# A change to a kernel

A Trainium2 kernel in raw Bass. Each change is traced through the code before it is run; then its result is given, and at the end why.

## The inputs

From the reference program:

~~~python
kernel_name = 'mk_adj_resnorm_d2_adj_r2_f394a6'
~~~

The reference program's inputs, by name, type and shape:

~~~text
x: float32 [8, 1024, 256]
adj: int32 [8, 1024, 1024]
L0_gnn_W: float32 [256, 256]
L0_gnn_b: float32 [256]
L0_gnn_attn: float32 [256, 256]
L1_gnn_attn_w: float32 [3, 512]
L1_gnn_attn_b: float32 [3]
L1_gnn_W1: float32 [3, 256, 1024]
L1_gnn_b1: float32 [3, 1024]
L1_gnn_W2: float32 [3, 1024, 256]
L1_gnn_b2: float32 [3, 256]
L1_gnn_g1: float32 [3, 256]
L1_gnn_beta1: float32 [3, 256]
L1_gnn_g2: float32 [3, 256]
L1_gnn_beta2: float32 [3, 256]
~~~

## The kernel

This version passes the check below. Parts that the changes do not touch are left out, as marked.

~~~python
from contextlib import ExitStack
import concourse.bass as bass
from concourse import mybir
P = 128
F32 = mybir.dt.float32
F32R = mybir.dt.float32r
BF16 = mybir.dt.bfloat16
I32 = mybir.dt.int32
ALU = mybir.AluOpType
ACT = mybir.ActivationFunctionType
KILO = 1024
MASKED = -1.0e30
# ... lines 13 to 15 left out
BANK = 512
# ... lines 17 to 20 left out
VS = 3
EARLY = 6
def shapes(x, w1):
    B, N, D = x.shape
    F = w1.shape[2]
# ... lines 26 to 32 left out
    for sem, value in waits:
# ... lines 34 to 40 left out
class Memory:
    ALIGN = 32
    def __init__(self, nc, ctx, x, w1):
        B, N, D, _, NT, KD, _ = shapes(x, w1)
# ... lines 45 to 51 left out
        first = -(-nc.sbuf_base // self.ALIGN) * self.ALIGN
        ctx.enter_context(nc.sbuf_tensor("arena", [P, (total + self.ALIGN) // 4], F32))
# ... lines 54 to 58 left out
        self.ident = self.place("ident", [P, P])
        self.A = ctx.enter_context(nc.psum_tensor("A", [P, BANK // P, BANK], F32))
        self.PT = ctx.enter_context(nc.psum_tensor("PT", [P, N], F32))
        self.Y = ctx.enter_context(nc.psum_tensor("Y", [P, BANK // P, D], F32))
        self.G = [self.PT[:, i * BANK:(i + 1) * BANK] for i in range(2)]
# ... lines 64 to 80 left out
def first_stage(nc, ctx, mem, x, adj, W, bias, attn, aw0, x1_dram, mask_dram, w1, s_next_x):
    B, N, D, _, NT, KD, _ = shapes(x, w1)
# ... lines 83 to 85 left out
    TC = BANK // P
# ... lines 87 to 91 left out
    def sb(name, shape, dt=F32, on="always"):
        return mem.place("a_" + name, shape, dt, on)
    def sem(name):
        return ctx.enter_context(nc.semaphore("a_" + name))
    ident = mem.ident
# ... lines 97 to 103 left out
    mv = sb("mv", [P, 2, 2])
    ve = sb("ve", [P, 2])
    rstd = sb("rstd", [P, 2])
    half = sb("half", [P, 1])
    eps = sb("eps", [P, 1])
# ... lines 109 to 128 left out
    xo = sb("xo", [P, 2, D], F32, "rows at work")
    aw = sb("aw", [P, 2, D], F32, "rows at work")
    prod = sb("prod", [P, 2, D], F32, "rows at work")
    S = [mem.A[:, 2 * i:2 * i + 2, :].rearrange("p a n -> p (a n)") for i in range(2)]
    PT = mem.PT
    O, J = (mem.Y[:, 2 * i:2 * i + 2, :].rearrange("p a d -> p (a d)") for i in range(2))
    s_id = sem("ident")
    s_idr = sem("ident_copies")
    s_half = sem("half")
# ... lines 138 to 271 left out
    def scalar(act, beside):
# ... lines 273 to 277 left out
        def proj_hi(b, par, p):
            part, c, k = p // (NC * KD), p % (NC * KD) // KD, p % KD
            act.wait_ge(s_mm, PJ * b + p + 1)
            src = bank(b, p)[:, :]
# ... lines 282 to 337 left out
    def vector(dve, beside):
# ... lines 339 to 347 left out
        def proj_lo(b, par, p):
            part, c, k = p // (NC * KD), p % (NC * KD) // KD, p % KD
            dve.wait_ge(s_phi, PJ * b + p + 1)
            src = bank(b, p)[:, :]
# ... lines 352 to 480 left out
    def tensor(pe, beside, line_copied):
# ... lines 482 to 490 left out
        def project(b, par, p, start):
# ... lines 492 to 499 left out
            if part == 0:
                for q in range(TC):
                    mm = pe.transpose(out[:, q * P:(q + 1) * P], xs[:, TC * c + q, k * P:(k + 1) * P], ident[:, :])
            elif part in (1, 2):
                src, w = (xT, wT) if part == 1 else (hT[par], at)
                pe.wait_ge(s_plo, PJ * b + NC * KD * (part - 1) + KD * (c + 1))
                cs, os = slice(c * BANK, (c + 1) * BANK), slice(k * P, (k + 1) * P)
                for i in range(KD):
                    mm = split_product(pe, out[:, :], (w[0][:, i, os], w[1][:, i, os]),
                                       (src[0][:, i, cs], src[1][:, i, cs]), i == 0, i == KD - 1)
            else:
                g = p % (NC * KD)
                for q in range(2):
                    ts = slice((2 * g + q) * P, (2 * g + q + 1) * P)
                    for i in range(KD):
                        o = out[:, q * D + i * P:q * D + (i + 1) * P]
                        pe.matmul(o, hT[par][0][:, i, ts], ident_r[:, :], start=True, stop=False)
                        mm = pe.matmul(o, hT[par][1][:, i, ts], ident_r[:, :], start=False, stop=True)
            mm.then_inc(s_mm, 1)
        def scores(b, par, j, start):
# ... lines 520 to 524 left out
            ts = slice(j * P, (j + 1) * P)
            for c in range(NC):
                cs = slice(c * BANK, (c + 1) * BANK)
                for k in range(KD):
                    mm = split_product(pe, S[j % 2][:, cs], (haT[par][0][:, k, ts], haT[par][1][:, k, ts]),
                                       (hT[par][0][:, k, cs], hT[par][1][:, k, cs]), k == 0, k == KD - 1)
            mm.then_inc(s_s, 1)
        def transpose_probs(b, j, start):
# ... lines 533 to 535 left out
            for g in range(2):
                if not start:
                    pe.wait_ge(s_tlo, 2 * n - 1 + g)
                for q in range(TC):
                    js = slice((TC * g + q) * P, (TC * g + q + 1) * P)
                    mm = pe.transpose(PT[:, js], t[j % 2][:, js], ident[:, :])
                mm.then_inc(s_tr, 1)
        def values(b, par, k, start):
# ... lines 544 to 553 left out
            for j in range(NT):
# ... lines 555 to 557 left out
                mm = pe.matmul(out[:, 0:D], hi[:, js], hn[par][1][:, j, :], start=False, stop=(j == NT - 1))
# ... lines 559 to 586 left out
def layer_buffers(nc, ctx, mem, x, w1, s_rows):
    B, N, D, F, NT, KD, KF = shapes(x, w1)
    L = Layers()
    def sb(name, shape, dt=F32, on="always"):
        return mem.place(name, shape, dt, on)
    def sem(name):
        return ctx.enter_context(nc.semaphore(name))
    LAYERS = w1.shape[0]
    DE = D + 2
    TC = BANK // P
    L.ident = mem.ident
    L.uv = mem.uv
    L.x = mem.x_rows
    L.A, L.G, L.Y, L.lines = mem.A, mem.G, mem.Y, mem.PT
    L.half = sb("half", [P, TC])
    L.minus = sb("minus", [P, TC])
    L.eps = sb("eps", [P, TC])
    L.ab = sb("ab", [P, LAYERS])
    L.ub = sb("ub", [P, 2, NT])
    L.vcol = sb("vcol", [P, NT])
    L.v8 = sb("v8", [P, VS, NT])
    L.v2 = sb("v2", [P, VS, NT])
    L.top = sb("top", [P, 2, NT])
    L.z = sb("z", [P, NT])
    L.small = sb("small", [P, 2, NT])
    L.m = sb("m", [P, NT])
    L.rcol = sb("rcol", [P, 2, NT])
    L.line = sb("line", [2 * NT, P])
    L.spare = sb("spare", [P, N], BF16)
    L.mask = [sb("mask0", [P, N], BF16)]
    mem.again("spare")
    L.early = sb("early", [P, TC, D])
    L.vrow = [sb("vrow0", [P, N], F32, "raw weights")]
    L.vrow.append(sb("vrow1", [P, N], F32, "xs"))
    L.mask += [sb(f"mask{i}", [P, N], BF16, "xs") for i in (1, 2)]
    L.t = sb("t", [P, NT, BANK], F32, "xT")
    L.rrow = sb("rrow", [P, 2, 2, BANK], F32, "weights")
    later = "adjacency and odd values"
    L.x_hi = [sb("x_hi0", [P, NT, DE], F32R, "even batch"), sb("x_hi1", [P, NT, DE], F32R, later)]
    L.x_lo = [sb("x_lo0", [P, NT, D], F32R, "even batch"), sb("x_lo1", [P, NT, D], F32R, later)]
    L.maskT = sb("maskT", [P, NT, BANK], BF16, "even batch")
    L.w = [sb(f"w{f}", [P, 4, D], F32R, "even batch" if f < EARLY else later) for f in range(KF)]
    L.x1 = sb("x1", [P, TC, D], F32, later)
    L.aw = sb("aw", [P, 2, D], F32, later)
    L.b1 = sb("b1", [P, LAYERS, KF], F32, later)
    L.b1_less = sb("b1_less", [P, LAYERS, KF], F32, later)
    L.g1 = sb("g1", [P, LAYERS, KD], F32, later)
    L.be1 = sb("be1", [P, LAYERS, KD], F32, later)
    L.b2 = sb("b2", [P, LAYERS, KD], F32, later)
    L.b2_parts = sb("b2_parts", [P, LAYERS, KD, 2], F32R, later)
    L.shift = sb("shift", [P, LAYERS, KD], F32, later)
    L.rinv = sb("rinv", [P, TC], F32, later)
    L.st = sb("st", [P, TC, 6], F32, later)
    L.mv = sb("mv", [P, TC, 2], F32, later)
    L.ve = sb("ve", [P, TC], F32, later)
    L.rstd = sb("rstd", [P, TC], F32, later)
    L.nm = sb("nm", [P, TC], F32, later)
    L.nmr = sb("nmr", [P, TC], F32, later)
    L.st2 = sb("st2", [P, TC, 6], F32, later)
    L.mv2 = sb("mv2", [P, TC, 2], F32, later)
    L.ve2 = sb("ve2", [P, TC], F32, later)
# ... lines 648 to 653 stand in the diff
    L.h_hi = sb("h_hi", [P, KD, BANK], F32R, "rows at work")
    L.h_lo = sb("h_lo", [P, KD, BANK], F32R, "rows at work")
    L.g = sb("g", [P, 2, BANK], F32, "probabilities transposed")
    L.g_hi = sb("g_hi", [P, G_RING, BANK], F32R, "probabilities transposed")
    L.g_lo = sb("g_lo", [P, G_RING, BANK], F32R, "probabilities transposed")
    L.xo = [sb("xo0", [P, TC, D], F32, "probabilities"), sb("xo1", [P, TC, D], F32, "odd keys")]
    L.prod = sb("prod", [P, 2, D], F32, "probabilities")
    L.g2 = sb("g2", [P, D], F32, "probabilities")
    L.be2 = sb("be2", [P, D], F32, "probabilities")
    L.s_consts = sem("consts")
    L.s_ones = sem("ones")
    L.s_columns = sem("columns")
    L.s_ab_in = sem("ab_in")
    L.s_b2 = sem("b2_parts")
    L.s_fold = sem("b2_folded")
    L.s_b1 = sem("b1_less")
    L.s_g2_in = sem("g2_in")
    L.s_aw_in = sem("aw_in")
    L.s_raw_in = sem("raw_in")
    L.s_raw_hi = sem("raw_hi")
    L.s_raw_lo = sem("raw_lo")
    L.s_split_out = sem("split_out")
    L.s_split_in = sem("split_in")
    L.s_x_hi = sem("x_hi")
    L.s_x_lo = sem("x_lo")
    L.s_vprep = sem("vprep")
    L.s_vlineT = sem("vlineT")
    L.s_vline = sem("vline")
    L.s_vline_out = sem("vline_out")
    L.s_vrow_in = [sem(f"vrow_in{i}") for i in range(2)]
    L.s_top = sem("top")
    L.s_cols = sem("cols")
    L.s_rlineT = sem("rlineT")
    L.s_rline = sem("rline")
    L.s_rline_out = sem("rline_out")
    L.s_rrow_in = [sem(f"rrow_in{i}") for i in range(2)]
    L.s_t = sem("t")
    L.s_tm = [sem(f"tm{i}") for i in range(4)]
    L.s_exp = sem("exp")
    L.s_lo = sem("lo")
    L.s_agg = sem("agg")
    L.s_rinv = sem("rinv")
    L.s_u = sem("u")
    L.s_st = sem("st")
    L.s_mv = sem("mv")
    L.s_rs = sem("rs")
    L.s_n1 = sem("n1")
    L.s_hT = sem("hT")
    L.s_h = sem("h")
    L.s_h_lo = sem("h_lo")
    L.s_ffn1 = sem("ffn1")
    L.s_gelu = sem("gelu")
    L.s_g_lo = sem("g_lo")
    L.s_ffn2 = sem("ffn2")
    L.s_st2 = sem("st2")
    L.s_mv2 = sem("mv2")
    L.s_rs2 = sem("rs2")
    L.s_n2 = sem("n2")
    L.s_scaled = sem("scaled")
# ... lines 713 to 719 stand in the diff
    L.s_x_in = s_rows
    L.s_mask = [sem(f"mask_in{i}") for i in range(MASKS)]
    L.s_maskT = [sem(f"maskT_in{i}") for i in range(2)]
    L.s_maskT_out = [sem(f"maskT_out{i}") for i in range(2)]
# ... lines 724 to 730 left out
def graph_layers(nc, L, stage, x, rows, out, mask, turned, split, vline, rline, par):
    attn_w, attn_b, W1, b1, W2, b2, g1, be1, g2, be2 = par
    B, N, D, F, NT, KD, KF = shapes(x, W1)
    LAYERS = W1.shape[0]
    DE, TC = D + 2, BANK // P
    NCH = N // BANK
    C = B * NCH
    K = LAYERS * C
    NB = LAYERS * B
    HALF = NT // 2
    COLS = 7 * NCH
# ... lines 742 to 747 left out
    FIRST = 2 * NT
# ... lines 749 to 755 left out
    def layer_of(k):
        return k // C
    def new_layer(k):
        return k % C == 0
# ... lines 760 to 763 left out
    def split_at(k):
        f = k % C - 4
        return [f] if layer_of(k) < LAYERS - 1 and 0 <= f < KF else []
# ... lines 767 to 770 left out
    def tops_of(k):
        first = TC * k + FIRST - 1
        return [r for r in range(max(first, FIRST), first + TC) if r < NT * NB]
    def sync(sp):
# ... lines 775 to 845 left out
        def load_raw(layer, f):
            n = KF * layer + f
            if n > 0:
                sp.wait_ge(L.s_split_out, 16 * n)
            raw_weights(layer, f, L.x1 if layer > 0 else L.early, L.s_raw_in)
# ... lines 851 to 853 left out
        def load_split(layer, f):
            if f == 0:
                sp.wait_ge(L.s_split_out, 16 * KF * (layer + 1))
            if layer > 0:
                sp.wait_ge(L.s_ffn2, KF * (C * layer - 1) + f + 1)
# ... lines 859 to 863 left out
        def load_norm2(layer):
            if layer == 0:
                sp.wait_ge(stage.s_tr, 2 * SLOTS)
            else:
                sp.wait_ge(L.s_scaled, 2 * C * layer)
            sp.dma_start(L.g2[:, :], g2[layer].partition_broadcast(P)).then_inc(L.s_g2_in, 16)
            sp.dma_start(L.be2[:, :], be2[layer].partition_broadcast(P)).then_inc(L.s_g2_in, 16)
        def load_attention(layer):
            if layer > 1:
                sp.wait_ge(L.s_uv, 2 * TC * C * (layer - 1))
# ... lines 874 to 889 stand in the diff
        def columns():
            sp.wait_ge(stage.s_pv, SLOTS)
            with nc.allow_non_contiguous_dma("columns of the layers' vectors"):
                for dst, src in ((L.b1, b1), (L.g1, g1), (L.be1, be1), (L.b2, b2)):
                    for layer in range(LAYERS):
                        sp.dma_start(dst[:, layer, :], src[layer].rearrange("(k p) -> p k", p=P)).then_inc(L.s_columns, 16)
# ... lines 896 to 934 left out
        def rest():
# ... lines 936 to 939 left out
            for f in range(EARLY, KF):
                load_split(0, f)
            sp.wait_ge(L.s_tm[3], 32)
            load_norm2(0)
            load_attention(1)
            follow()
        def follow():
            for k in range(K + 2):
                tops = tops_of(k)
                if k % 2 == 0 and k < K - 2:
                    load_x(k // 2 + 1)
                if k == 0:
                    load_r(2)
# ... lines 953 to 964 stand in the diff
                if arriving:
                    for f in range(3):
                        load_split(arriving, f)
                if k >= 2 and layer_of(k - 2) < LAYERS - 1:
                    store(k - 2)
                if k + 2 < K:
# ... lines 971 to 975 left out
                for f in split_at(k):
                    store_split(layer_of(k) + 1, f)
                if arriving:
                    for f in range(3, KF - 3):
# ... lines 980 to 984 left out
                if arriving:
                    load_split(arriving, KF - 3)
# ... lines 987 to 1003 stand in the diff
            pool.memset(L.x_hi[i][:, :, D:D + 1].bitcast(F32), 1.0).then_inc(L.s_ones, 1)
            pool.memset(L.x_hi[i][:, :, D + 1:DE].bitcast(F32), 0.0).then_inc(L.s_ones, 1)
        def v_prepare(n):
            slot = NCH * n % C
            both = L.uv[:, slot:slot + NCH, :, :]
            if n >= B:
                pool.wait_ge(L.s_uv, 2 * TC * (NCH * n + NCH - C))
# ... lines 1011 to 1019 left out
            pool.tensor_scalar(L.ub[:, n % 2, :].rearrange("p (c t) -> p c t", c=NCH), both[:, :, 0, :],
                               L.ab[:, n // B:n // B + 1], None, ALU.add).then_inc(L.s_vprep, 1)
# ... lines 1022 to 1027 left out
        def row_columns(n, part):
            done = COLS * n + COLS // NCH * part
# ... lines 1030 to 1044 left out
            pool.tensor_tensor(L.rcol[:, 0, cs], L.ub[:, n % 2, cs], L.m[:, cs], ALU.subtract).then_inc(L.s_cols, 1)
            pool.tensor_tensor(L.rcol[:, 1, cs], L.small[:, 1, cs], L.m[:, cs], ALU.subtract).then_inc(L.s_cols, 1)
        def deviation1(k):
# ... lines 1048 to 1050 left out
            pool.tensor_tensor(L.ve[:, :], L.mv[:, :, 1], L.eps[:, :], ALU.add).then_inc(L.s_rs, 1)
            pool.wait_ge(L.s_rs, 4 * k + 1)
            pool.tensor_tensor(L.rstd[:, :], L.ve[:, :], L.half[:, :], ALU.pow).then_inc(L.s_rs, 1)
            pool.tensor_tensor(L.nm[:, :], L.mv[:, :, 0], L.minus[:, :], ALU.mult).then_inc(L.s_rs, 1)
            pool.wait_ge(L.s_rs, 4 * k + 3)
            pool.tensor_tensor(L.nmr[:, :], L.nm[:, :], L.rstd[:, :], ALU.mult).then_inc(L.s_rs, 1)
        def deviation2(m):
            if m >= 1:
                pool.wait_ge(L.s_n2, TC * m)
            pool.wait_ge(L.s_mv2, TC * (m + 1))
            pool.tensor_tensor(L.ve2[:, :], L.mv2[:, :, 1], L.eps[:, :], ALU.add).then_inc(L.s_rs2, 1)
            pool.wait_ge(L.s_rs2, 4 * m + 1)
            pool.tensor_tensor(L.rstd2[:, :], L.ve2[:, :], L.half[:, :], ALU.pow).then_inc(L.s_rs2, 1)
# ... lines 1064 to 1074 stand in the diff
                pool.wait_ge(L.s_maskT[g // 2], 16 * (k + 1))
                pool.dma_start(L.t[:, 2 * g:2 * g + 2, :], L.maskT[:, 2 * g:2 * g + 2, :], accum_op=ALU.add).then_inc(L.s_tm[g], 16)
        def beside(slot):
            if slot == 0:
                pool.memset(L.half[:, :], -0.5).then_inc(L.s_consts, 1)
                pool.memset(L.eps[:, :], EPS).then_inc(L.s_consts, 1)
                pool.memset(L.minus[:, :], -1.0).then_inc(L.s_consts, 1)
# ... lines 1082 to 1097 left out
            if slot == LAST + 2:
                row_columns(1, 1)
                add_masks(0, range(1))
            if slot in (LAST + 3, LAST + 4, LAST + 5):
                g = slot - LAST - 2
                add_masks(0, range(g, g + 1))
            if slot == LAST + 7:
                add_masks(1, range(2))
        def rest():
            add_masks(1, range(2, 4))
            deviation1(0)
            pool.wait_ge(stage.s_pv, SLOTS)
            pool.wait_ge(stage.s_t, SLOTS)
# ... lines 1111 to 1117 stand in the diff
                    for part in range(NCH):
# ... lines 1119 to 1134 stand in the diff
            act.wait_ge(L.s_vlineT, n + 1)
            if n == 1:
                act.wait_ge(L.s_vline_out, 16)
            if n >= 2:
                act.wait_ge(L.s_rline_out, 16 * (n - 1))
            act.activation(L.line[0:NT, :], src, ACT.Copy).then_inc(L.s_vline, 1)
        def copy_r_line(n, src):
            act.wait_ge(L.s_rlineT, n + 1)
            act.wait_ge(L.s_vline_out, 16 * min(n + 2, NB))
            act.activation(L.line[:, :], src, ACT.Copy).then_inc(L.s_rline, 1)
# ... lines 1145 to 1153 left out
        def exps(k, j):
            n = NT * k + j
            bias = L.v2[:, k // 2 % VS, j:j + 1]
# ... lines 1157 to 1159 left out
            if n >= P_RING:
                act.wait_ge(L.s_agg, n - P_RING + 1)
            act.activation(L.pT[0][:, n % P_RING, :], L.t[:, j, :], ACT.Exp, bias=bias).then_inc(L.s_exp, 1)
# ... lines 1163 to 1168 stand in the diff
                act.wait_ge(stage.s_uv, 2 * SLOTS)
# ... lines 1170 to 1178 stand in the diff
                act.wait_ge(L.s_rs, 4 * (k + 1))
            act.activation(L.u[:, t, :], L.u[:, t, :], ACT.Identity, bias=L.nmr[:, t:t + 1],
                           scale=L.rstd[:, t:t + 1]).then_inc(L.s_n1, 1)
        def n2(m):
            xo = L.xo[m % 2]
            act.wait_ge(L.s_rs2, 4 * (m + 1))
            if m >= 2:
                act.wait_ge(L.s_xst, 16 * (m - 1))
# ... lines 1187 to 1192 stand in the diff
            if new_layer(m) and f == 0:
                act.wait_ge(L.s_b1, 2 * (layer_of(m) + 1))
            act.wait_ge(L.s_ffn1, n + 1)
            if n == 0:
                act.wait_ge(stage.s_pv, SLOTS)
            if n >= 2:
                act.wait_ge(L.s_g_lo, n - 1)
            act.activation(L.g[:, n % 2, :], L.G[f % 2][:, :], ACT.Gelu, bias=bias).then_inc(L.s_gelu, 1)
            if n >= G_RING:
                act.wait_ge(L.s_ffn2, n - G_RING + 1)
            act.activation(L.g_hi[:, n % G_RING, :], L.G[f % 2][:, :], ACT.Gelu, bias=bias).then_inc(L.s_gelu, 1)
# ... lines 1204 to 1225 left out
        def rest():
            for j in range(6, NT):
# ... lines 1228 to 1249 stand in the diff
                        x_hi(k + 2)
                    if f == 3:
                        for n in v_made(k):
                            copy_v_line(n, L.A[0:NT, 2, 0:P])
                        for n in r_made(k):
                            copy_r_line(n, L.A[0:2 * NT, 0, 0:P])
                    if f in (5, 6) and k < K:
                        for t in (0, 1) if f == 5 else (2, 3):
                            n1(k, t)
                    if f == 1 and k < K:
                        for i in split_at(k):
                            raw_hi(layer_of(k) + 1, i)
# ... lines 1262 to 1267 stand in the diff
            n, s = r // NT, r % NT
            if s == 0:
# ... lines 1270 to 1274 left out
            dve.tensor_tensor_reduce(out=L.spare[:, :], in0=L.vrow[VROW_AT[n]][:, :], in1=L.mask[MASK_AT[r]][:, :], scale=1.0, scalar=LOWEST,
                                     op0=ALU.add, op1=ALU.max, accum_out=L.top[:, n % 2, s:s + 1]).then_inc(L.s_top, 1)
        def score(k, j):
# ... lines 1278 to 1285 left out
            dve.scalar_tensor_tensor(L.t[:, j, :], L.rrow[:, 0, k % 2, :], L.v8[:, k // 2 % VS, j:j + 1], L.rrow[:, 1, k % 2, :],
                                     ALU.add, ALU.max).then_inc(L.s_t, 1)
# ... lines 1288 to 1292 left out
        def sums(k):
# ... lines 1294 to 1301 left out
            for t in range(TC):
                dve.scalar_tensor_tensor(L.u[:, t, :], L.A[:, t, 0:D], L.rinv[:, t:t + 1], L.x[:, k // 2 % 2, TC * (k % 2) + t, :],
                                         ALU.mult, ALU.add).then_inc(L.s_u, 1)
        def stats1(k):
            n = TC * k
            for t in range(TC):
                dve.wait_ge(L.s_u, n + t + 1)
                dve.bn_stats(L.st[:, t, :], L.u[:, t, :]).then_inc(L.s_st, 1)
            if k >= 1:
                dve.wait_ge(L.s_rs, 4 * k)
            for t in range(TC):
                dve.wait_ge(L.s_st, n + t + 1)
                dve.bn_aggr(L.mv[:, t, :], L.st[:, t, :]).then_inc(L.s_mv, 1)
        def stats2(m):
            n = TC * m
            for t in range(TC):
                if t == 0:
# ... lines 1319 to 1325 stand in the diff
            if step == 0:
                dve.wait_ge(L.s_n2, TC * (m + 1))
                if new_layer(m):
                    dve.wait_ge(L.s_g2_in, 32 * (layer_of(m) + 1))
                dve.tensor_tensor(xo[:, :, :], xo[:, :, :], L.g2[:, :].unsqueeze(1).to_broadcast([P, TC, D]),
                                  ALU.mult).then_inc(L.s_scaled, 1)
                return
            dve.wait_ge(L.s_scaled, 2 * m + 1)
            dve.tensor_tensor(xo[:, :, :], xo[:, :, :], L.be2[:, :].unsqueeze(1).to_broadcast([P, TC, D]),
                              ALU.add).then_inc(L.s_scaled, 1)
        def projections(m, tiles):
            slot = m % C
            xo = L.xo[m % 2]
            if 0 in tiles:
                dve.wait_ge(L.s_scaled, 2 * (m + 1))
                if new_layer(m):
                    dve.wait_ge(L.s_aw_in, 32 * (layer_of(m) + 1))
# ... lines 1343 to 1349 left out
        def x_lo(j, half):
# ... lines 1351 to 1353 left out
            dve.tensor_tensor(L.x_lo[par][:, s:s + 2, :], L.x[:, par, s:s + 2, :], L.x_hi[par][:, s:s + 2, 0:D].bitcast(F32),
                              ALU.subtract).then_inc(L.s_x_lo, 1)
        def less_b2(layer):
            dve.wait_ge(L.s_fold, layer + 1)
            folded = L.Y[:, 0, 0:2 * KF].rearrange("p (f i) -> p f i", i=2)
            dve.scalar_tensor_tensor(L.b1_less[:, layer, :], folded[:, :, 0], -1.0, L.b1[:, layer, :], ALU.mult,
                                     ALU.add).then_inc(L.s_b1, 1)
            dve.wait_ge(L.s_b1, 2 * layer + 1)
            dve.scalar_tensor_tensor(L.b1_less[:, layer, :], folded[:, :, 1], -1.0, L.b1_less[:, layer, :], ALU.mult,
                                     ALU.add).then_inc(L.s_b1, 1)
        def h_lo(m):
            for i in range(KD):
                dve.wait_ge(L.s_h, 2 * (KD * m + i + 1))
                dve.tensor_tensor(L.h_lo[:, i, :], L.h[:, i, :], L.h_hi[:, i, :].bitcast(F32), ALU.subtract).then_inc(L.s_h_lo, 1)
        def g_lo(m, f):
            n = KF * m + f
# ... lines 1370 to 1398 stand in the diff
            dve.tensor_tensor(to[:, 0:4:2, :].bitcast(F32R), to[:, 0:4:2, :], to[:, 1:4:2, :],
                              ALU.subtract).then_inc(L.s_raw_lo, 1)
        def shifts():
            dve.wait_ge(L.s_columns, 16 * 4 * LAYERS)
            dve.tensor_copy(L.b2_parts[:, :, :, 0], L.b2[:, :, :]).then_inc(L.s_b2, 1)
            dve.wait_ge(L.s_b2, 1)
            dve.tensor_tensor(L.b2_parts[:, :, :, 1], L.b2[:, :, :], L.b2_parts[:, :, :, 0].bitcast(F32),
                              ALU.subtract).then_inc(L.s_b2, 1)
            dve.tensor_tensor(L.shift[:, :, :], L.be1[:, :, :], L.b2[:, :, :], ALU.add).then_inc(L.s_b2, 1)
# ... lines 1408 to 1442 left out
        def rest():
            p_lo(1, 0)
            sums(0)
# ... lines 1446 to 1454 stand in the diff
                    for j in range(LEAD, LEAD + 2):
                        p_lo(k, j)
                if old:
                    stats2(k - 2)
                if agg:
# ... lines 1460 to 1464 left out
                if agg:
                    p_lo(k, NT - 1)
                if k == 1:
# ... lines 1468 to 1476 stand in the diff
                        row_top(r)
# ... lines 1478 to 1485 stand in the diff
                        for j in SCORED[f]:
                            score(k + 1, j)
                    if k == 1 and f in (2, 3):
                        x_lo(2, f - 2)
                    if f in (2, 3) and old:
                        scaled(k - 2, f - 2)
                    if f in (4, 5) and k + 2 < K:
# ... lines 1493 to 1505 stand in the diff
                    if f == 3 and agg:
                        for i in split_at(k):
                            raw_lo(layer_of(k) + 1, i)
# ... lines 1509 to 1514 stand in the diff
            pe.wait_ge(L.s_vprep, 4 * n + 1)
            pe.transpose(dst, L.vcol[:, :], L.ident[:, :]).then_inc(L.s_vlineT, 1)
        def r_line(n, dst):
            pe.wait_ge(L.s_cols, COLS * (n + 1))
            pe.transpose(dst, L.rcol[:, :, :].rearrange("p a s -> p (a s)"), L.ident[:, :]).then_inc(L.s_rlineT, 1)
# ... lines 1520 to 1523 left out
                pe.wait_ge(L.s_rline, R_AT[slot] + 1)
        def transpose_n1(m):
# ... lines 1526 to 1536 stand in the diff
            if k == 0:
                pe.wait_ge(stage.s_t, SLOTS)
# ... lines 1539 to 1544 left out
            for j in range(NT):
                n = NT * k + j
                pe.wait_ge(L.s_lo, n + 1)
                for t in range(TC):
                    ts = slice(t * P, (t + 1) * P)
# ... lines 1550 to 1552 left out
                    mm = pe.matmul(L.A[:, t, 0:D], hi, L.x_lo[par][:, j, :], start=False, stop=(j == NT - 1))
                mm.then_inc(L.s_agg, 1)
# ... lines 1555 to 1563 left out
        def fold_b2(layer):
# ... lines 1565 to 1572 left out
            for f in range(KF):
                for part in range(2):
                    for i in range(KD):
                        mm = pe.matmul(L.Y[:, 0, 2 * f:2 * f + 2], w1_part(part, f, i), L.b2_parts[:, layer, i, :],
                                       start=(f == 0 and part == 0 and i == 0), stop=(f == KF - 1 and part == 1 and i == KD - 1))
            mm.then_inc(L.s_fold, 1)
        def up(m, f):
# ... lines 1580 to 1584 left out
            for i in range(KD):
                mm = split_product(pe, L.G[f % 2][:, :], (w1_part(0, f, i), w1_part(1, f, i)),
                                   (L.h_hi[:, i, :], L.h_lo[:, i, :]), i == 0, i == KD - 1)
            mm.then_inc(L.s_ffn1, 1)
        def down(m, f):
# ... lines 1590 to 1592 left out
            for t in range(TC):
                ts = slice(t * P, (t + 1) * P)
                hi, lo = L.g_hi[:, n % G_RING, ts], L.g_lo[:, n % G_RING, ts]
                pe.matmul(L.Y[:, t, :], hi, w2_part(0, f), start=False, stop=False)
                pe.matmul(L.Y[:, t, :], hi, w2_part(1, f), start=False, stop=False)
                mm = pe.matmul(L.Y[:, t, :], lo, w2_part(0, f), start=False, stop=last and t % 2 == 1)
            mm.then_inc(L.s_ffn2, 1)
# ... lines 1600 to 1604 left out
            if slot in R_AT:
                r_line(R_AT[slot], L.lines[0:2 * NT, 0:P])
        def rest():
# ... lines 1608 to 1614 stand in the diff
                    fold_b2(layer_of(k - 1))
                up(k - 1, 0)
                up(k - 1, 1)
                residual(k - 1)
                for f in range(KF):
                    if f + 2 < KF:
                        up(k - 1, f + 2)
                    if f == 1 and k < K:
                        pe.wait_ge(L.s_u, TC * (k + 1))
                        for n in v_made(k):
                            v_line(n, L.A[0:NT, 2, 0:P])
# ... lines 1626 to 1631 stand in the diff
    engines.sync, engines.gpsimd, engines.scalar, engines.vector, engines.tensor = sync, gpsimd, scalar, vector, tensor
    return engines
def program(nc, x, adj, L0_W, L0_b, L0_attn, attn_w, attn_b, W1, b1, W2, b2, g1, beta1, g2, beta2, out):
    B, N, D, _, NT, _, _ = shapes(x, W1)
    TC = BANK // P
    C = B * N // BANK
    layers = W1.shape[0]
    rows = nc.dram_tensor("rows", (layers * C * TC, P, D), F32, kind="Internal").ap()
    mask = nc.dram_tensor("mask", (B * NT, P, N), BF16, kind="Internal").ap()
    turned = nc.dram_tensor("turned", (C, 2, P, NT // 2, BANK), BF16, kind="Internal").ap()
# ... lines 1642 to 1652 left out
        L = layer_buffers(nc, ctx, mem, x, W1, s_rows)
# ... lines 1654 to 1698 left out
~~~

## The check

Each version is built for the chip and then run in the instruction-level simulator with its race detector on. The run must end, and the outputs must be finite and agree with the reference within bounds. A version can fail by a data race, a semaphore race, a deadlock, NaN or inf, wrong values, a read of memory that it has not written, or a refusal by the build. The simulator fills memory that was never written with NaN and refuses most reads of bytes that still belong to an earlier tile. The race detector takes semaphore waits and drains, with what follows from them, as order. Queue order serves between TensorE's matmuls and transposes, except in the row-tile case below; on another engine it does not order a compute instruction's write after an earlier compute instruction's read, whatever the distance. It also counts as data races, when nothing orders them, two engines on one PSUM bank and 32-partition quadrant, reads included; two matmuls from different row tiles of one tiling mode into one bank and quadrant; and two Pool instructions in which different Q7 cores both read or both write the same 16 partitions, the cores being counted from each operand's start partition. A wait on an engine's compute instruction covers its earlier compute instructions. Most reads of SBUF or PSUM bytes last written under another tensor's name are refused, padding included.

## Change 1, to the kernel above

~~~diff
--- before.py
+++ after.py
@@ -648,6 +648,12 @@
     L.rstd2 = sb("rstd2", [P, TC], F32, later)
     L.nm2 = sb("nm2", [P, TC], F32, later)
     L.nmr2 = sb("nmr2", [P, TC], F32, later)
+    L.st3 = sb("st3", [P, TC, 6], F32, later)
+    L.mv3 = sb("mv3", [P, TC, 2], F32, later)
+    L.ve3 = sb("ve3", [P, TC], F32, later)
+    L.rstd3 = sb("rstd3", [P, TC], F32, later)
+    L.nm3 = sb("nm3", [P, TC], F32, later)
+    L.nmr3 = sb("nmr3", [P, TC], F32, later)
     L.pT = [sb("pT_hi", [P, P_RING, BANK], F32R, "odd keys"), sb("pT_lo", [P, P_RING, BANK], F32R, "odd keys")]
     L.u = sb("u", [P, TC, D], F32, "odd keys")
     L.h = sb("h", [P, KD, BANK], F32, "rows at work")
@@ -713,7 +719,12 @@
     L.s_uv = sem("uv")
     L.s_xst = sem("xst")
     L.s_x1_in = sem("x1_in")
+    L.s_x1b = sem("x1b")
     L.s_fin = sem("fin")
+    L.s_fin_st = sem("fin_st")
+    L.s_tail = sem("tail")
+    L.s_tail_rs = sem("tail_rs")
+    L.s_nmr = sem("tail_nmr")
     L.s_fin_mv = sem("fin_mv")
     L.s_fin_rs = sem("fin_rs")
     L.s_out = sem("out")
@@ -874,16 +885,15 @@
             for i in range(2):
                 sp.dma_start(L.aw[:, i, :], attn_w[layer, i * D:(i + 1) * D].partition_broadcast(P)).then_inc(L.s_aw_in, 16)
         def load_x1(m):
-            if m == K - C:
-                sp.wait_ge(L.s_split_out, 16 * KF * LAYERS)
-            else:
-                sp.wait_ge(L.s_fin, m - (K - C))
+            sp.wait_ge(L.s_split_out, 16 * KF * LAYERS)
             sp.dma_start(L.x1[:, :, :], rows[m - (K - C)]).then_inc(L.s_x1_in, 16)
         def store(m):
             xo = L.xo[m % 2]
             if layer_of(m) == LAYERS - 1:
-                sp.wait_ge(L.s_out, TC * (m - (K - C) + 1))
-                sp.dma_start(out[m - (K - C)], xo[:, :, :]).then_inc(L.s_xst, 16)
+                for t in range(0, TC, 2) if m == K - 1 else (0,):
+                    n = TC if m < K - 1 else 2
+                    sp.wait_ge(L.s_out, TC * (m - (K - C)) + t + n)
+                    sp.dma_start(out[m - (K - C)][:, t:t + n, :], xo[:, t:t + n, :]).then_inc(L.s_xst, 16)
             else:
                 sp.wait_ge(L.s_scaled, 2 * (m + 1))
                 sp.dma_start(rows[m + C], xo[:, :, :]).then_inc(L.s_xst, 16)
@@ -953,12 +963,10 @@
                 if k + 1 < C:
                     for half in range(2):
                         store_maskT(k + 1, half)
-                if 2 <= k and layer_of(k - 2) == LAYERS - 1:
-                    load_x1(k - 2)
+                if k == K - C:
+                    load_x1(K - 1)
                 if k % 2 == 1 and k + 2 < K:
                     load_r(k + 2)
-                for f in split_at(k):
-                    load_raw(layer_of(k) + 1, f)
                 for r in tops[:2]:
                     load_mask(r + MASKS)
                 arriving = layer_of(k) if k < K and new_layer(k) else 0
@@ -987,17 +995,19 @@
                     load_split(arriving, KF - 2)
                 for r in tops[2:]:
                     load_mask(r + MASKS)
+                for f in split_at(k + 1):
+                    load_raw(layer_of(k + 1) + 1, f)
                 if arriving:
                     load_split(arriving, KF - 1)
                 if k + 2 < K:
                     load_maskT(k + 2, 1)
-                if k >= 2 and layer_of(k - 2) == LAYERS - 1:
-                    store(k - 2)
+                if k >= 3 and layer_of(k - 3) == LAYERS - 1:
+                    store(k - 3)
                 if 2 <= k <= K and new_layer(k - 1):
                     load_norm2(layer_of(k - 1))
                     if layer_of(k - 1) + 1 < LAYERS:
                         load_attention(layer_of(k - 1) + 1)
-            sp.wait_ge(L.s_xst, 16 * K)
+            sp.wait_ge(L.s_xst, 16 * (K + 1))
         return beside, rest
     def gpsimd(pool):
         def ones(i):
@@ -1064,11 +1074,30 @@
             pool.tensor_tensor(L.nm2[:, :], L.mv2[:, :, 0], L.minus[:, :], ALU.mult).then_inc(L.s_rs2, 1)
             pool.wait_ge(L.s_rs2, 4 * m + 3)
             pool.tensor_tensor(L.nmr2[:, :], L.nm2[:, :], L.rstd2[:, :], ALU.mult).then_inc(L.s_rs2, 1)
+        def add_first_rows(m):
+            pool.wait_ge(L.s_scaled, 2 * (m + 1))
+            pool.dma_start(L.xo[m % 2][:, :, :], rows[m - (K - C)], accum_op=ALU.add).then_inc(L.s_fin, 16)
+        def last_deviations():
+            for n, mv, ve, rstd, done, first in ((0, L.mv2, L.ve2, L.rstd2, L.s_mv2, TC * (K - 1)),
+                                                 (1, L.mv3, L.ve3, L.rstd3, L.s_fin_mv, TC * (C - 1))):
+                for p in range(2):
+                    ts = slice(2 * p, 2 * p + 2)
+                    if p == 0:
+                        pool.wait_ge((L.s_n2, L.s_out)[n], first)
+                    pool.wait_ge(done, first + 2 * p + 2)
+                    pool.tensor_tensor(ve[:, ts], mv[:, ts, 1], L.eps[:, ts], ALU.add).then_inc(L.s_tail_rs, 1)
+                    pool.wait_ge(L.s_tail_rs, 4 * n + 2 * p + 1)
+                    pool.tensor_tensor(rstd[:, ts], ve[:, ts], L.half[:, ts], ALU.pow).then_inc(L.s_tail_rs, 1)
         def deviation3(i):
+            if i >= 1:
+                pool.wait_ge(L.s_out, TC * i)
             pool.wait_ge(L.s_fin_mv, TC * (i + 1))
-            pool.tensor_tensor(L.ve2[:, :], L.mv2[:, :, 1], L.eps[:, :], ALU.add).then_inc(L.s_fin_rs, 1)
-            pool.wait_ge(L.s_fin_rs, 2 * i + 1)
-            pool.tensor_tensor(L.rstd2[:, :], L.ve2[:, :], L.half[:, :], ALU.pow).then_inc(L.s_fin_rs, 1)
+            pool.tensor_tensor(L.ve3[:, :], L.mv3[:, :, 1], L.eps[:, :], ALU.add).then_inc(L.s_fin_rs, 1)
+            pool.wait_ge(L.s_fin_rs, 4 * i + 1)
+            pool.tensor_tensor(L.rstd3[:, :], L.ve3[:, :], L.half[:, :], ALU.pow).then_inc(L.s_fin_rs, 1)
+            pool.tensor_tensor(L.nm3[:, :], L.mv3[:, :, 0], L.minus[:, :], ALU.mult).then_inc(L.s_fin_rs, 1)
+            pool.wait_ge(L.s_fin_rs, 4 * i + 3)
+            pool.tensor_tensor(L.nmr3[:, :], L.nm3[:, :], L.rstd3[:, :], ALU.mult).then_inc(L.s_fin_rs, 1)
         def add_masks(k, groups):
             for g in groups:
                 pool.wait_ge(L.s_t, NT * k + 2 * g + 2)
@@ -1111,7 +1140,7 @@
             for i in range(2):
                 pool.wait_ge(stage.s_mst[i], 16 * SLOTS // 2)
             ones(1)
-            for k in range(1, K + 2):
+            for k in range(1, K + 1):
                 if k >= 2:
                     deviation2(k - 2)
                 if k % 2 == 0 and (k + 2) // 2 < NB:
@@ -1119,16 +1148,17 @@
                         row_columns((k + 2) // 2, part)
                 for n in v_made(k):
                     v_prepare(n)
-                if k + 1 < K:
-                    add_masks(k + 1, range(1))
                 if k < K:
                     deviation1(k)
                 if k + 1 < K:
-                    add_masks(k + 1, range(1, 3))
-                if k - 2 >= K - C:
+                    add_masks(k + 1, range(2))
+                if K - C <= k - 2 < K - 1:
+                    add_first_rows(k - 2)
+                if k + 1 < K:
+                    add_masks(k + 1, range(2, 4))
+                if K - C <= k - 2 < K - 1:
                     deviation3(k - 2 - (K - C))
-                if k + 1 < K:
-                    add_masks(k + 1, range(3, 4))
+            last_deviations()
         return beside, rest
     def scalar(act):
         def copy_v_line(n, src):
@@ -1163,6 +1193,7 @@
             act.activation(L.t[:, j, :], L.t[:, j, :], ACT.Exp, bias=bias).then_inc(L.s_exp, 1)
         def h(m, i):
             layer = layer_of(m)
+            src = L.G[i][:, :] if m < K - 1 else L.A[:, i, :]
             act.wait_ge(L.s_hT, KD * m + i + 1)
             if m == 0 and i == 0:
                 act.wait_ge(L.s_b2, 3)
@@ -1170,9 +1201,9 @@
                 for j in range(2):
                     act.wait_ge(stage.s_st[j], 16 * SLOTS // 2)
             if m >= 1:
-                act.wait_ge(L.s_ffn2, KF * m)
+                act.wait_ge(L.s_ffn1, KF * m)
             for dst in (L.h, L.h_hi):
-                act.activation(dst[:, i, :], L.G[i][:, :], ACT.Identity, bias=L.shift[:, layer, i:i + 1],
+                act.activation(dst[:, i, :], src, ACT.Identity, bias=L.shift[:, layer, i:i + 1],
                                scale=L.g1[:, layer, i:i + 1]).then_inc(L.s_h, 1)
         def n1(k, t):
             if t == 0:
@@ -1187,6 +1218,26 @@
             for t in range(TC):
                 act.activation(xo[:, t, :], L.Y[:, t, :], ACT.Identity, bias=L.nmr2[:, t:t + 1],
                                scale=L.rstd2[:, t:t + 1]).then_inc(L.s_n2, 1)
+        def final_norm(m):
+            i = m - (K - C)
+            xo = L.xo[m % 2]
+            act.wait_ge(L.s_fin_rs, 4 * (i + 1))
+            for t in range(TC):
+                act.activation(xo[:, t, :], xo[:, t, :], ACT.Identity, bias=L.nmr3[:, t:t + 1],
+                               scale=L.rstd3[:, t:t + 1]).then_inc(L.s_out, 1)
+        def last_rows():
+            xo = L.xo[(K - 1) % 2]
+            act.wait_ge(L.s_xst, 16 * (K - 2))
+            for p in range(2):
+                act.wait_ge(L.s_nmr, p + 1)
+                for t in (2 * p, 2 * p + 1):
+                    act.activation(xo[:, t, :], L.Y[:, t, :], ACT.Identity, bias=L.nmr2[:, t:t + 1],
+                                   scale=L.rstd2[:, t:t + 1]).then_inc(L.s_n2, 1)
+            for p in range(2):
+                act.wait_ge(L.s_nmr, 2 + p + 1)
+                for t in (2 * p, 2 * p + 1):
+                    act.activation(xo[:, t, :], xo[:, t, :], ACT.Identity, bias=L.nmr3[:, t:t + 1],
+                                   scale=L.rstd3[:, t:t + 1]).then_inc(L.s_out, 1)
         def gelu(m, f):
             n = KF * m + f
             bias = L.b1_less[:, layer_of(m), f:f + 1]
@@ -1228,22 +1279,21 @@
                 exps(0, j)
             for j in range(LEAD):
                 exps(1, j)
-            for k in range(1, K + 2):
-                ffn = k <= K
+            for k in range(1, K + 1):
                 for j in range(LEAD, NT):
                     if k < K:
                         exps(k, j)
                     if k == 1 and j == NT - 3:
                         for t in range(TC):
                             n1(0, t)
-                if ffn:
-                    for i in range(KD):
-                        h(k - 1, i)
+                for i in range(KD):
+                    h(k - 1, i)
                 if k >= 2:
                     n2(k - 2)
                 for f in range(KF):
-                    if ffn:
-                        gelu(k - 1, f)
+                    gelu(k - 1, f)
+                    if f == 2 and k - 3 >= K - C:
+                        final_norm(k - 3)
                     if f == 1 and k == 1:
                         x_hi(2)
                     if f == 2 and k + 2 < K:
@@ -1262,6 +1312,8 @@
                 if k + 1 < K:
                     for j in range(LEAD):
                         exps(k + 1, j)
+            final_norm(K - 2)
+            last_rows()
         return beside, rest
     def vector(dve):
         def row_top(r):
@@ -1319,7 +1371,7 @@
                     dve.wait_ge(L.s_ffn2, KF * (m + 1))
                 dve.bn_stats(L.st2[:, t, :], L.Y[:, t, :]).then_inc(L.s_st2, 1)
             for t in range(TC):
-                dve.wait_ge(L.s_st2, n + TC * max(0, m - (K - C)) + t + 1)
+                dve.wait_ge(L.s_st2, n + t + 1)
                 dve.bn_aggr(L.mv2[:, t, :], L.st2[:, t, :]).then_inc(L.s_mv2, 1)
         def scaled(m, step):
             xo = L.xo[m % 2]
@@ -1370,29 +1422,56 @@
             dve.wait_ge(L.s_gelu, 2 * (n + 1))
             dve.tensor_tensor(L.g_lo[:, n % G_RING, :], L.g[:, n % 2, :], L.g_hi[:, n % G_RING, :].bitcast(F32),
                               ALU.subtract).then_inc(L.s_g_lo, 1)
-        def final_sum(m):
-            i = m - (K - C)
-            xo = L.xo[m % 2]
-            dve.wait_ge(L.s_x1_in, 16 * (i + 1))
-            dve.wait_ge(L.s_scaled, 2 * (m + 1))
-            dve.tensor_tensor(xo[:, :, :], xo[:, :, :], L.x1[:, :, :], ALU.add).then_inc(L.s_fin, 1)
         def final_stats(m):
             i = m - (K - C)
             xo = L.xo[m % 2]
-            n = TC * i
-            dve.wait_ge(L.s_fin, i + 1)
+            dve.wait_ge(L.s_fin, 16 * (i + 1))
             for t in range(TC):
-                dve.bn_stats(L.st2[:, t, :], xo[:, t, :]).then_inc(L.s_st2, 1)
+                dve.bn_stats(L.st3[:, t, :], xo[:, t, :]).then_inc(L.s_fin_st, 1)
+            if i >= 1:
+                dve.wait_ge(L.s_fin_rs, 4 * i)
             for t in range(TC):
-                dve.wait_ge(L.s_st2, TC * (m + 1) + n + t + 1)
-                dve.bn_aggr(L.mv2[:, t, :], L.st2[:, t, :]).then_inc(L.s_fin_mv, 1)
-        def final_norm(m):
-            i = m - (K - C)
+                dve.wait_ge(L.s_fin_st, TC * i + t + 1)
+                dve.bn_aggr(L.mv3[:, t, :], L.st3[:, t, :]).then_inc(L.s_fin_mv, 1)
+        def first_rows_shifted():
+            dve.wait_ge(L.s_x1_in, 16)
+            dve.tensor_tensor(L.x1[:, :, :], L.x1[:, :, :], L.be2[:, :].unsqueeze(1).to_broadcast([P, TC, D]), ALU.add).then_inc(L.s_x1b, 1)
+        def last_rows():
+            m = K - 1
             xo = L.xo[m % 2]
-            dve.wait_ge(L.s_fin_rs, 2 * (i + 1))
-            for t in range(TC):
-                dve.tensor_scalar(xo[:, t, :], xo[:, t, :], L.mv2[:, t, 0:1], L.rstd2[:, t:t + 1], ALU.subtract,
-                                  ALU.mult).then_inc(L.s_out, 1)
+            dve.wait_ge(L.s_ffn2, KF * K)
+            for p in range(2):
+                for t in (2 * p, 2 * p + 1):
+                    dve.bn_stats(L.st2[:, t, :], L.Y[:, t, :]).then_inc(L.s_st2, 1)
+                for t in (2 * p, 2 * p + 1):
+                    dve.wait_ge(L.s_st2, TC * m + t + 1)
+                    dve.bn_aggr(L.mv2[:, t, :], L.st2[:, t, :]).then_inc(L.s_mv2, 1)
+                if p == 0:
+                    dve.wait_ge(L.s_n2, TC * m)
+            for p in range(2):
+                ts = slice(2 * p, 2 * p + 2)
+                dve.wait_ge(L.s_tail_rs, 2 * p + 2)
+                dve.scalar_tensor_tensor(L.nmr2[:, ts], L.mv2[:, ts, 0], -1.0, L.rstd2[:, ts], ALU.mult, ALU.mult).then_inc(L.s_nmr, 1)
+            for p in range(2):
+                ts = slice(2 * p, 2 * p + 2)
+                dve.wait_ge(L.s_n2, TC * m + 2 * p + 2)
+                dve.tensor_tensor(xo[:, ts, :], xo[:, ts, :], L.g2[:, :].unsqueeze(1).to_broadcast([P, 2, D]), ALU.mult).then_inc(L.s_tail, 1)
+                dve.wait_ge(L.s_tail, 2 * p + 1)
+                dve.wait_ge(L.s_x1b, 1)
+                dve.tensor_tensor(xo[:, ts, :], xo[:, ts, :], L.x1[:, ts, :], ALU.add).then_inc(L.s_tail, 1)
+            for p in range(2):
+                dve.wait_ge(L.s_tail, 2 * p + 2)
+                for t in (2 * p, 2 * p + 1):
+                    dve.bn_stats(L.st3[:, t, :], xo[:, t, :]).then_inc(L.s_fin_st, 1)
+                if p == 0:
+                    dve.wait_ge(L.s_out, TC * (C - 1))
+                for t in (2 * p, 2 * p + 1):
+                    dve.wait_ge(L.s_fin_st, TC * (C - 1) + t + 1)
+                    dve.bn_aggr(L.mv3[:, t, :], L.st3[:, t, :]).then_inc(L.s_fin_mv, 1)
+            for p in range(2):
+                ts = slice(2 * p, 2 * p + 2)
+                dve.wait_ge(L.s_tail_rs, 4 + 2 * p + 2)
+                dve.scalar_tensor_tensor(L.nmr3[:, ts], L.mv3[:, ts, 0], -1.0, L.rstd3[:, ts], ALU.mult, ALU.mult).then_inc(L.s_nmr, 1)
         def raw_lo(layer, f):
             to = L.x1 if layer > 0 else L.early
             dve.wait_ge(L.s_raw_hi, KF * layer + f + 1)
@@ -1446,9 +1525,9 @@
             p_lo(1, 1)
             stats1(0)
             p_lo(1, 2)
-            for k in range(1, K + 2):
+            for k in range(1, K + 1):
                 old = 2 <= k
-                agg, ffn, after = k < K, k <= K, k + 1 < K
+                agg, after = k < K, k + 1 < K
                 projected = old and layer_of(k - 2) < LAYERS - 1
                 tops = tops_of(k)
                 if agg:
@@ -1468,9 +1547,8 @@
                     shifts()
                     for r in tops_of(0):
                         row_top(r)
-                if ffn:
-                    h_lo(k - 1)
-                if ffn and new_layer(k - 1):
+                h_lo(k - 1)
+                if new_layer(k - 1):
                     less_b2(layer_of(k - 1))
                 if k > 1:
                     for r in tops[1:2]:
@@ -1478,8 +1556,7 @@
                 if agg:
                     sums(k)
                 for f in range(KF):
-                    if ffn:
-                        g_lo(k - 1, f)
+                    g_lo(k - 1, f)
                     if f == 1 and agg:
                         stats1(k)
                     if after:
@@ -1493,13 +1570,10 @@
                         x_lo(k + 2, f - 4)
                     if f >= 4 and projected:
                         projections(k - 2, (f - 4,))
-                    if old and not projected:
-                        if f == 4:
-                            final_sum(k - 2)
-                        if f == 5:
-                            final_stats(k - 2)
-                        if f == 7:
-                            final_norm(k - 2)
+                    if old and not projected and f == 6:
+                        final_stats(k - 2)
+                    if k == K and f == 4:
+                        first_rows_shifted()
                     if f in (6, 7) or k == 1 and f in (4, 5):
                         for r in tops[f - 4:f - 3]:
                             row_top(r)
@@ -1509,6 +1583,7 @@
                 if after:
                     for j in range(LEAD):
                         p_lo(k + 1, j)
+            last_rows()
         return beside, rest
     def tensor(pe):
         def v_line(n, dst):
@@ -1526,11 +1601,12 @@
             pe.wait_ge(L.s_n1, TC * (m + 1))
             if m == 0:
                 pe.wait_ge(stage.s_tlo, 2 * SLOTS)
-            else:
+            elif m < K - 1:
                 pe.wait_ge(L.s_gelu, 2 * KF * m)
             for i in range(KD):
+                dst = L.G[i] if m < K - 1 else L.A[:, i, :]
                 for t in range(TC):
-                    mm = pe.transpose(L.G[i][:, t * P:(t + 1) * P], L.u[:, t, i * P:(i + 1) * P], L.ident[:, :])
+                    mm = pe.transpose(dst[:, t * P:(t + 1) * P], L.u[:, t, i * P:(i + 1) * P], L.ident[:, :])
                 mm.then_inc(L.s_hT, 1)
         def aggregate(k):
             par = k // 2 % 2
@@ -1608,7 +1684,8 @@
             aggregate(0)
             aggregate(1)
             for k in range(1, K + 1):
-                transpose_n1(k - 1)
+                if k < K:
+                    transpose_n1(k - 1)
                 if 1 < k < K:
                     aggregate(k)
                 if new_layer(k - 1):
@@ -1626,6 +1703,8 @@
                     if f == 2:
                         for n in r_made(k):
                             r_line(n, L.A[0:2 * NT, 0, 0:P])
+                    if k == K - 1 and f == KF - 1:
+                        transpose_n1(K - 1)
                     down(k - 1, f)
         return beside, line_copied, rest
     engines = Engines()
~~~

### Trace

1. Hunks in order.
- 648: six new SBUF columns, st3 to nmr3, under `later`.
- 713: semaphores x1b, fin_st, tail, tail_rs, tail_nmr.
- 874: `load_x1` waits only for `s_split_out`. `store` makes two half stores for K-1.
- 953: `load_x1(K - 1)` once, at k == K-C. `load_raw` leaves its place.
- 987: `load_raw` for `split_at(k + 1)` near the end of the body; last-layer store is now `store(k - 3)`; final wait is `16 * (K + 1)`.
- 1064: Pool gains `add_first_rows` (accumulating DMA) and `last_deviations`; `deviation3` is rewritten.
- 1111, 1119: Pool loop ends at K, masks regrouped.
- 1163, 1170: `h` reads A for K-1 and waits on `s_ffn1`.
- 1187: ACT gains `final_norm` and `last_rows`.
- 1228, 1262: ACT loop ends at K, then both tails.
- 1319, 1370: DVE st2 counts, `final_stats`, `first_rows_shifted`, `last_rows`.
- 1446 to 1509: DVE loop ends at K.
- 1526, 1608, 1626: the last transpose goes to A and is issued in iteration K-1, f == KF-1.

2. New columns: six small tensors, (24+8+4+4+4+4)*4 = 192 bytes per partition before padding. Growth is small. Each is written before its first read: bn_stats writes st3, bn_aggr mv3, Pool ve3, rstd3 and nm3, Pool or DVE nmr3.

3. `load_raw` moved. Does load n still follow store n-1? In body k the sync queue runs `store_split` for `split_at(k)` and later `load_raw` for `split_at(k + 1)`, one f higher. `sp.wait_ge(L.s_split_out, 16 * n)` is met by an earlier issued store. First trip: k = 3 loads f = 0, where n = 0 takes no wait for layer 0. No cycle appears.

4. `load_x1(K - 1)` at k = K-C. All last-layer splits are made in the layer before, so 16*KF*LAYERS is reachable, and that wait also frees x1 from raw use. It gives `s_x1_in` 16, matching `dve.wait_ge(L.s_x1_in, 16)`. Closed.

5. `h(m)` now waits `s_ffn1 >= KF*m`. TensorE's readers of h_hi are `up(m-1, f)` and perhaps `residual(m-1)`, whose body is left out. Residual is issued before up(m-1, 2), so the last up of m-1 covers it; the Trainium skill's tensor engine page says MATMULs complete in program order. G for m < K-1 is still guarded by `s_gelu`, 2*KF*m.

6. The last transpose into A banks 0 and 1. Has sums(K-1) finished reading A? `s_n1 >= TC*K` follows rs, mv, st and u, so it has. Does up(K-1, 0) overwrite G while gelu(K-2, KF-2) reads it? Up's waits are left out; if it waits for h_lo(K-1), that wait covers ACT's h(K-1), queued after those gelus. Can PE stall at f = KF-1 waiting for n1(K-1)? ACT needs gelus only up to f = 6, whose ups are already issued, and Pool's deviation1(K-1) precedes its first-row work. No cycle.

7. `add_first_rows(m)`: wait `s_scaled >= 2(m+1)`, then an accumulate DMA from Pool, which is SWDGE as required. DVE's `final_stats(m)` waits `s_fin >= 16*(i+1)`. The next add waits for scaled(m+1), which DVE executes after final_stats(m), so two adds never fill one count. ACT's `final_norm` follows `s_fin_rs`, 4(i+1), and Pool makes four increments per i. Closed.

8. Tail counts. Pool makes s_tail_rs increments 1..8; waits 2, 4, 6, 8 by DVE and 1, 3, 5, 7 by Pool match. s_nmr rises 1..4, matching ACT's waits 1, 2, 3, 4. s_tail rises 1..4; waits 1, 2, 3, 4 are all reached. s_n2 reaches TC*K. s_out reaches TC*(C-1) from final_norm up to K-2, then TC*C from `last_rows`.

9. Order of xo reuse. n2(m) waits `16 * (m - 1)`, meaning stores 0..m-2. In ACT trip k, n2(k-2) needs store(k-4), issued in sync trip k-1 after final_norm(k-4) of ACT trip k-1. Closed. ACT `last_rows` waits `16 * (K - 2)`, meaning stores 0..K-3. Could store(K-2) help meet that count? It is issued once final_norm(K-2) ends, which is queued before that wait, and no printed wait makes it follow completion of store(K-3). Both are SP DMAs on one semaphore, and the skill's DMA page says completion is not FIFO per issuing engine. That is a possible semaphore race, depending on how the detector treats one queue.

10. Who issues store(K-1)? The loop header is `for k in range(K + 2):`, outside every hunk; the hunk offsets before and after it agree at +10, so it stands. The last k is K+1. The branch is `if k >= 3 and layer_of(k - 3) == LAYERS - 1: store(k - 3)`, so the last call is store(K-2). The other branch, `layer_of(k - 2) < LAYERS - 1`, gives at k = K+1 layer_of(K-1) = LAYERS-1 and is skipped. The old code called store(k-2) and reached K-1 at k = K+1; the shift by one was made without a further trip. The lines from the loop end to the final wait are fully printed in the hunk and hold no call of store.

11. Count of s_xst. Stores 0..K-2 each issue one DMA (`(0,)` for m < K-1), so K-1 increments of 16. The two half stores of K-1 would bring it to K+1, but they are never issued. `sp.wait_ge(L.s_xst, 16 * (K + 1))` therefore waits for 16K+16 with at most 16K-16 arriving. The increments by sync are the only ones printed for s_xst. The sync engine never ends, on every schedule, and the last chunk of out is never written.

12. Weighing. The missing store(K-1) is certain: two DMAs short at the final wait. The shared count in step 9 is met slightly earlier in time, but it rests on whether the detector calls two DMAs of one queue unordered. The forecast is a hang of the sync engine at its closing wait, with the step 9 race as the main alternative.

Verdict before the run: it deadlocks (chance of passing: 3 in 100).

### Result

The version failed with a semaphore race.

~~~text
SemaphoreRace: SP (I-2130) increments semaphore 196:xst from 736 to 752 and is not ordered after Activation (I-10894)'s wait for it >= 736, which can be met by SP (I-2128) (incremented it to 736) and also by this update: on hardware the wait may pass after either.
~~~

## Trying a fix

Step 9: 736 is 16 * (K - 2), with K = 48; I-2128 is store(K-3), I-2130 is store(K-2), unordered against I-10894. The wait must precede final_norm(K-2), whose `s_out` releases that store. Step 10's store(K-1) is also missing and must be supplied.

~~~diff
--- before.py
+++ after.py
@@ -1008,4 +1008,5 @@
                     if layer_of(k - 1) + 1 < LAYERS:
                         load_attention(layer_of(k - 1) + 1)
+            store(K - 1)
             sp.wait_ge(L.s_xst, 16 * (K + 1))
         return beside, rest
@@ -1228,5 +1229,4 @@
         def last_rows():
             xo = L.xo[(K - 1) % 2]
-            act.wait_ge(L.s_xst, 16 * (K - 2))
             for p in range(2):
                 act.wait_ge(L.s_nmr, p + 1)
@@ -1313,4 +1313,5 @@
                     for j in range(LEAD):
                         exps(k + 1, j)
+            act.wait_ge(L.s_xst, 16 * (K - 2))
             final_norm(K - 2)
             last_rows()
~~~

The moved wait still guards the reused xo buffer, and store(K-2) now follows it through `s_out`. Store(K-3) needs only final_norm(K-3), already queued, so no cycle appears. The added call makes the two half stores, so K - 1 + 2 = K + 1 increments of 16 meet the closing wait. The remaining risk is a fault that the first message hid, in the tail's new buffers or in left-out waits; it looks small. Chance of passing: 84 in 100.

The patched version passed the check.

The run confirms that the patched version passes, though it was not run on a chip. The patch cures the race; `final_norm(K - 2)` now waits for store(K-3), an overlap given up. No run tested `store(K - 1)` alone. "The wait must precede" is too strong: a separate semaphore would also serve. "Needs only final_norm(K-3)" is false: SP must also pass its earlier waits.

## Why change 1 failed

An increment that a wait does not count is safe when ordered after that wait, or after the increments that it counted. The Trainium skill's DMA page gives the reason on the chip: two DMAs in flight on one semaphore can fill a count before the first has landed. ACT could then overwrite `xo[(K - 1) % 2]` while store(K-3) still reads it.

Before the change `load_x1` of the next chunk was queued behind each last-layer store, and `final_sum` waited for `s_x1_in` before the next store's release. That load likely ordered the stores' increments, if both DMAs ran on the same engines. The change removed it.

For the missing store the rule is arithmetic: a loop whose body moves to `store(k - 3)` needs one more trip or a call after it, or its closing count cannot be reached.

The trace in hindsight. Step 9 named the very pair, and step 12 ranked it below the hang because it rested on "whether the detector calls two DMAs of one queue unordered". The check takes waits and drains, with what follows from them, as order, and step 9 had found no such wait. The race also comes before the closing wait, as step 12 itself noted.

Step 9 closed `n2` by asking only whether the store arrives. It should also have asked whether the next store could meet the wait. For m > K-C that store needs `final_norm(m-1)`, which ACT queues after the wait; for earlier m the printed lines do not answer.

Step 3 erred: `split_at(4)` gives f = 0 with layer 1, so n is KF, and the wait is 16*KF, not absent.

The hang of steps 10 and 11 is sound by the code, but no run showed it. At most 16 * 47 = 752 could arrive against 784. The patched version removes it with `store(K - 1)` after the loop.

To carry over. When an engine waits for a count on a shared semaphore, list the increments that the wait does not count. For each, find what orders it after the wait or after the counted increments. If there is nothing, and the wait can also be met by that increment in place of a counted one, the version has a semaphore race, whatever else is wrong with it.
